# Start-up and tail of the pre-LN GNN kernel: first loads and first adjacency tile split into chunks, first-quad VectorE order, and a finer-grained last output block

A Trainium2 kernel in raw Bass, reviewed for correctness before it was run.

## The reference

~~~python
import numpy as np
import jax
import jax.numpy as jnp
def _softmax(x, axis=-1):
    return jax.nn.softmax(x, axis=axis)
def _gelu(x):
    return jax.nn.gelu(x, approximate=True)
def _silu(x):
    return jax.nn.silu(x)
def _sigmoid(x):
    return jax.nn.sigmoid(x)
def _layernorm(x, axis=-1, eps=1e-05):
    m = jnp.mean(x, axis=axis, keepdims=True)
    v = jnp.var(x, axis=axis, keepdims=True)
    return (x - m) / jnp.sqrt(v + eps)
def _scatter_add(tgt, idx, src, axis=0):
    return tgt.at[idx].add(src)
def _segment_sum(src, seg, n):
    return jax.ops.segment_sum(src, seg, n)
kernel_name = 'mk_adj_preln_d1_adj_r2_21d00f'
def setup_inputs(seed: int=0):
    np.random.seed(seed)
    _w = jnp.asarray
    def _rec_inputs():
        import jax
        import jax.numpy as jnp
        _gk = jax.random.key(seed)
        x = -0.0002928 + 1 * jax.random.normal(jax.random.fold_in(_gk, 1), (4096, 256), jnp.float32)
        _a = jax.random.bernoulli(jax.random.fold_in(_gk, 2), 0.000488281, (4096, 4096))
        _a = jnp.logical_or(_a, jnp.swapaxes(_a, -1, -2))
        _a = jnp.logical_or(_a, jnp.eye(4096, dtype=bool))
        _af = _a.astype(jnp.float32)
        _af = _af * jax.random.uniform(jax.random.fold_in(_gk, 3), (4096, 4096), jnp.float32, 0.05, 1)
        adj = _af
        return (x, adj)
    x, adj = _rec_inputs()
    def _L0_gnn_setup():
        import jax, jax.numpy as jnp
        import numpy as np
        N_NODES = 4096
        DIM = 256
        key = jax.random.key(seed)
        k1, k2, k3, k4 = jax.random.split(key, 4)
        x = jax.random.normal(k1, (N_NODES, DIM), dtype=jnp.float32)
        adj = jax.random.uniform(k2, (N_NODES, N_NODES), dtype=jnp.float32)
        bound = 1.0 / np.sqrt(DIM)
        W = jax.random.uniform(k3, (DIM, DIM), minval=-bound, maxval=bound, dtype=jnp.float32)
        b = jax.random.uniform(k4, (DIM,), minval=-bound, maxval=bound, dtype=jnp.float32)
        return {'x': x, 'adj': adj, 'W': W, 'b': b}
    _L0_gnn_all = _L0_gnn_setup()
    _L0_gnn_in = {k: v for k, v in _L0_gnn_all.items() if k in ('W', 'b')}
    del _L0_gnn_all
    return {'x': x, 'adj': adj, 'L0_gnn_W': _L0_gnn_in['W'], 'L0_gnn_b': _L0_gnn_in['b']}
def reference(x, adj, L0_gnn_W, L0_gnn_b):
    import jax
    import jax.numpy as jnp
    def _L0_gnn_ref(x, adj, W, b):
        import jax, jax.numpy as jnp
        import numpy as np
        N_NODES = 4096
        DIM = 256
        agg = jnp.matmul(adj, x)
        out = jnp.matmul(agg, W.T) + b
        return jax.nn.relu(out)
    h = jnp.maximum(_layernorm(x, axis=-1), 0.0)
    x = x + _L0_gnn_ref(h, adj, L0_gnn_W, L0_gnn_b)
    return x
_drawn_inputs = setup_inputs
def setup_inputs(seed=0):
    import zlib
    import numpy as np
    out = dict(_drawn_inputs(seed))
    spreads = {}
    factors = {'L0_gnn_b': 2.722}
    for name, (base, spread) in spreads.items():
        noise = np.random.default_rng([zlib.crc32(name.encode()), seed]).standard_normal(out[name].shape)
        drawn = base * np.exp(spread * noise) if base else spread * noise
        out[name] = jnp.asarray(drawn.astype(out[name].dtype))
    for name, factor in factors.items():
        out[name] = (out[name] * factor).astype(out[name].dtype)
    return out
~~~

## The kernel before

This version passed the check below.

~~~python
import concourse.bass as bass
from concourse import mybir
from contextlib import ExitStack
P = 128
def bass_preln_gnn_residual(
    nc: bass.Bass,
    x: bass.AP,
    x_t: bass.AP,
    adj_t: bass.AP,
    w_t: bass.AP,
    b_cols: bass.AP,
    out_t: bass.AP,
):
    fp32 = mybir.dt.float32
    fp32r = mybir.dt.float32r
    ALU = mybir.AluOpType
    ACT = mybir.ActivationFunctionType
    N, D = x.shape
    TILES = N // P
    KB = D // P
    BANK = 512
    CHUNKS = 2
    GW = CHUNKS * BANK
    GROUPS = N // GW
    LAST = GROUPS - 1
    SUMS = KB * CHUNKS
    U = 4
    QUADS = TILES // U
    AHEAD = 2
    EPS = 1e-5
    WARM_UP = 12
    x_v = x.rearrange("(p t) d -> p t d", t=TILES)
    adj_v = adj_t.rearrange("(p t) i -> p t i", t=TILES)
    xt_v = x_t.rearrange("(o p) i -> p o i", p=P)
    out_v = out_t.rearrange("(o p) i -> p o i", p=P)
    wt_v = w_t.rearrange("(k p) o -> p k o", p=P)
    ctx = ExitStack()
    with ctx:
        def sb(name, shape, dt=fp32):
            return ctx.enter_context(nc.sbuf_tensor(name, shape, dt))
        def sem(name):
            return ctx.enter_context(nc.semaphore(name))
        x_sb = sb("x_sb", [P, TILES, D])
        w_sb = sb("w_sb", [P, KB, D])
        w_hi = sb("w_hi", [P, KB, D], fp32r)
        w_lo = sb("w_lo", [P, KB, D], fp32r)
        b_sb = sb("b_sb", [P, KB])
        minus_half = sb("minus_half", [P, 1])
        eps_d = sb("eps_d", [P, 1])
        total = sb("total", [P, U])
        neg_mean = sb("neg_mean", [P, U])
        squares = sb("squares", [P, U, D])
        square_sum = sb("square_sum", [P, U])
        var_d = sb("var_d", [P, U])
        rstd = sb("rstd", [P, U])
        warm = sb("warm", [P, BANK], mybir.dt.bfloat16)
        centred = sb("centred", [P, U, D])
        h_ring = sb("h_ring", [P, U, 2, D], fp32r)
        h_store = sb("h_store", [P, TILES, 2, D])
        adj_in = sb("adj_in", [P, U, GW])
        adj_hi = sb("adj_hi", [P, U, GW], fp32r)
        adj_lo = sb("adj_lo", [P, U, GW], fp32r)
        agg_hi = sb("agg_hi", [P, KB, GW], fp32r)
        agg_lo = sb("agg_lo", [P, KB, GW], fp32r)
        xt_sb = sb("xt_sb", [P, KB, GW])
        out_sb = sb("out_sb", [P, KB, GW])
        banks = [ctx.enter_context(nc.psum_tensor(f"bank{i}", [P, BANK], fp32)) for i in range(2 * SUMS)]
        s_w = sem("w_landed")
        s_b = sem("b_landed")
        s_x0 = sem("first_x_landed")
        s_x = sem("x_landed")
        s_adj = [sem(f"adj_landed{i}") for i in range(U)]
        s_xt = sem("xt_landed")
        s_const = sem("constants_ready")
        s_warm = sem("warm_ready")
        s_whi = sem("w_hi_made")
        s_wlo = sem("w_lo_made")
        s_total = sem("total_made")
        s_mean = sem("neg_mean_made")
        s_square = sem("square_sum_made")
        s_var = sem("var_d_made")
        s_rstd = sem("rstd_made")
        s_centred = sem("centred_made")
        s_hhi = sem("h_hi_made")
        s_hlo = sem("h_lo_made")
        s_hst = [sem(f"h_stored{k}") for k in range(U)]
        s_hring = sem("h_staged")
        s_hi = sem("adj_hi_made")
        s_lo = sem("adj_lo_made")
        s_pe = sem("tiles_summed")
        s_chunk = sem("last_group_chunks_summed")
        s_ahi = sem("agg_hi_made")
        s_alo = sem("agg_lo_made")
        s_prod = sem("w_products_done")
        s_relu = sem("relu_made")
        s_sum = sem("residual_added")
        s_out = sem("out_stored")
        s_last = [sem(f"out_stored_last{i}") for i in range(SUMS)]
        block = ctx.enter_context(nc.Block())
        def bank(g, block_, c):
            return banks[(g % 2) * SUMS + c * KB + block_]
        GROUP_BANKS = [(c, kb) for c in range(CHUNKS) for kb in range(KB)]
        def chunk(c):
            return slice(c * BANK, (c + 1) * BANK)
        @block.sync
        def _(sp):
            def load_x(q, tiles):
                at = bass.ds(q * U + AHEAD, tiles)
                sp.dma_start(x_sb[:, at, :], x_v[:, at, :]).then_inc(s_x, 16)
            def load_adj(g, q, k, fresh):
                if not fresh:
                    sp.wait_ge(s_hi, g * TILES + (q - 1) * U + k + 1)
                    sp.wait_ge(s_lo, g * TILES + (q - 1) * U + k + 1)
                sp.dma_start(adj_in[:, k, :], adj_v[:, bass.ds(q * U + k, 1), g * GW:(g + 1) * GW]
                             ).then_inc(s_adj[k], 16)
            def keep_h(q, k):
                sp.wait_ge(s_hlo, q * U + k + 1)
                sp.dma_start(h_store[:, bass.ds(q * U + k, 1), :, :], h_ring[:, k, :, :].bitcast(fp32)).then_inc(s_hst[k], 16)
            def quad0(q, x_tiles):
                sp.wait_ge(s_x, 16 * q)
                load_x(q, x_tiles)
                for k in range(U):
                    load_adj(0, q, k, False)
                    keep_h(q - 1, k)
            sp.dma_start(x_sb[:, 0:AHEAD, :], x_v[:, 0:AHEAD, :]).then_inc(s_x0, 16)
            load_adj(0, 0, 0, True)
            load_x(0, U)
            for k in range(1, U):
                load_adj(0, 0, k, True)
            with sp.Fori(1, QUADS - 1) as q:
                quad0(q, U)
            quad0(QUADS - 1, U - AHEAD)
            for k in range(U):
                load_adj(1, 0, k, False)
                keep_h(QUADS - 1, k)
            for g in range(1, GROUPS):
                with sp.Fori(1 if g == 1 else 0, QUADS) as q:
                    for k in range(U):
                        load_adj(g, q, k, False)
            for i, (c, o) in enumerate(GROUP_BANKS):
                sp.wait_ge(s_sum, LAST * SUMS + i + 1)
                at = LAST * GW + c * BANK
                sp.dma_start(out_v[:, o, at:at + BANK], out_sb[:, o, chunk(c)]).then_inc(s_last[i], 16)
            for s in s_last:
                sp.wait_ge(s, 16)
            sp.wait_ge(s_out, 16 * LAST)
        @block.gpsimd
        def _(pool):
            nc.gpsimd.memset(minus_half[:], -0.5).then_inc(s_const, 1)
            nc.gpsimd.memset(eps_d[:], D * EPS).then_inc(s_const, 1)
            pool.dma_start(w_sb[:], wt_v).then_inc(s_w, 16)
            pool.dma_start(b_sb[:], b_cols).then_inc(s_b, 16)
            pool.wait_ge(s_const, 2)
            def root(t, k, fresh):
                pool.wait_ge(s_square, t + 1)
                nc.gpsimd.tensor_tensor(var_d[:, k:k + 1], square_sum[:, k:k + 1], eps_d[:],
                                        ALU.add).then_inc(s_var, 1)
                pool.wait_ge(s_var, t + 1)
                if not fresh:
                    pool.wait_ge(s_hlo, t - U + 1)
                nc.gpsimd.tensor_tensor(rstd[:, k:k + 1], var_d[:, k:k + 1], minus_half[:],
                                        ALU.pow).then_inc(s_rstd, 1)
            for t in range(AHEAD):
                root(t, t, True)
            for k in range(U):
                root(k + AHEAD, (k + AHEAD) % U, k + AHEAD < U)
            with pool.Fori(1, QUADS - 1) as q:
                for k in range(U):
                    root(q * U + k + AHEAD, (k + AHEAD) % U, False)
            for t in range(TILES - U + AHEAD, TILES):
                root(t, t % U, False)
            pool.dma_start(xt_sb[:], xt_v[:, :, 0:GW]).then_inc(s_xt, 16)
            for g in range(LAST):
                pool.wait_ge(s_sum, (g + 1) * SUMS)
                pool.dma_start(out_v[:, :, g * GW:(g + 1) * GW], out_sb[:]).then_inc(s_out, 16)
                pool.dma_start(xt_sb[:], xt_v[:, :, (g + 1) * GW:(g + 2) * GW]).then_inc(s_xt, 16)
        @block.vector
        def _(dve):
            def adj_rest(g, q, k):
                dve.wait_ge(s_hi, g * TILES + q * U + k + 1)
                nc.vector.tensor_tensor(adj_lo[:, k, :], adj_in[:, k, :], adj_hi[:, k, :].bitcast(fp32),
                                        ALU.subtract).then_inc(s_lo, 1)
            def add_up(t, k):
                nc.vector.reduce_sum(total[:, k:k + 1], x_sb[:, bass.ds(t, 1), :],
                                     mybir.AxisListType.XY).then_inc(s_total, 1)
            def centre(t, k, fresh):
                dve.wait_ge(s_total, t + 1)
                if not fresh:
                    dve.wait_ge(s_square, t - U + 1)
                nc.vector.tensor_scalar(neg_mean[:, k:k + 1], total[:, k:k + 1], -1.0 / D, None,
                                        ALU.mult).then_inc(s_mean, 1)
                dve.wait_ge(s_mean, t + 1)
                nc.vector.tensor_scalar(centred[:, k, :], x_sb[:, bass.ds(t, 1), :],
                                        neg_mean[:, k:k + 1], 0.0, ALU.add, ALU.max
                                        ).then_inc(s_centred, 1)
            def h_rest(t, k):
                dve.wait_ge(s_hhi, t + 1)
                nc.vector.scalar_tensor_tensor(out=h_ring[:, k, 1, :], in0=centred[:, k, :],
                                               scalar=rstd[:, k:k + 1],
                                               in1=h_ring[:, k, 0, :].bitcast(fp32),
                                               op0=ALU.mult, op1=ALU.subtract).then_inc(s_hlo, 1)
            def quad0(q, first, last):
                for k in range(U):
                    t = q * U + k
                    ka = (k + AHEAD) % U
                    ahead = not (last and k + AHEAD >= U)
                    adj_rest(0, q, k)
                    if ahead:
                        if k == 0:
                            dve.wait_ge(s_x, 16 * (q + 1))
                        add_up(t + AHEAD, ka)
                    h_rest(t, k)
                    if ahead:
                        centre(t + AHEAD, ka, first and k + AHEAD < U)
            nc.vector.memset(warm[:], 0.0).then_inc(s_warm, 1)
            dve.wait_ge(s_x0, 16)
            for t in range(AHEAD):
                add_up(t, t)
                centre(t, t, True)
            quad0(0, True, False)
            with dve.Fori(1, QUADS - 1) as q:
                quad0(q, False, False)
            quad0(QUADS - 1, False, True)
            dve.wait_ge(s_whi, 1)
            nc.vector.scalar_tensor_tensor(out=w_lo[:], in0=w_sb[:], scalar=D ** 0.5,
                                           in1=w_hi[:].bitcast(fp32),
                                           op0=ALU.mult, op1=ALU.subtract).then_inc(s_wlo, 1)
            def sums_rest(g):
                for i, (c, kb) in enumerate(GROUP_BANKS):
                    dve.wait_ge(s_ahi, g * SUMS + i + 1)
                    nc.vector.tensor_tensor(agg_lo[:, kb, chunk(c)], bank(g, kb, c)[:],
                                            agg_hi[:, kb, chunk(c)].bitcast(fp32),
                                            ALU.subtract).then_inc(s_alo, 1)
            def add_residual(g):
                dve.wait_ge(s_xt, 16 * (g + 1))
                for i, (c, o) in enumerate(GROUP_BANKS):
                    dve.wait_ge(s_relu, g * SUMS + i + 1)
                    nc.vector.tensor_tensor(out_sb[:, o, chunk(c)], out_sb[:, o, chunk(c)],
                                            xt_sb[:, o, chunk(c)], ALU.add).then_inc(s_sum, 1)
            for g in range(1, GROUPS):
                for k in range(U):
                    adj_rest(g, 0, k)
                sums_rest(g - 1)
                for k in range(U):
                    adj_rest(g, 1, k)
                add_residual(g - 1)
                with dve.Fori(2, QUADS) as q:
                    for k in range(U):
                        adj_rest(g, q, k)
            sums_rest(LAST)
            add_residual(LAST)
        @block.scalar
        def _(act):
            def adj_rounded(g, q, k, fresh):
                n = g * TILES + q * U + k
                act.wait_ge(s_adj[k], 16 * (g * QUADS + q + 1))
                if not fresh:
                    act.wait_ge(s_pe, n - U + 1)
                nc.scalar.activation(adj_hi[:, k, :], adj_in[:, k, :], ACT.Copy).then_inc(s_hi, 1)
            def square_up(t, k, fresh):
                act.wait_ge(s_mean, t + 1)
                if not fresh:
                    act.wait_ge(s_rstd, t - U + 1)
                nc.scalar.activation(squares[:, k, :], x_sb[:, bass.ds(t, 1), :], ACT.Square,
                                     bias=neg_mean[:, k:k + 1], accum_out=square_sum[:, k:k + 1]
                                     ).then_inc(s_square, 1)
            def h_rounded(q, k, fresh):
                t = q * U + k
                act.wait_ge(s_rstd, t + 1)
                if not fresh:
                    act.wait_ge(s_pe, t - U + 1)
                    act.wait_ge(s_hst[k], 16 * q)
                act.wait_ge(s_centred, t + 1)
                nc.scalar.activation(h_ring[:, k, 0, :], centred[:, k, :],
                                     ACT.Copy, scale=rstd[:, k:k + 1]).then_inc(s_hhi, 1)
            def stage_h(q, k, fresh):
                if fresh:
                    act.wait_ge(s_hst[k], 16 * QUADS)
                nc.scalar.activation(h_ring[:, k, :, :], h_store[:, bass.ds(q * U + k, 1), :, :],
                                     ACT.Copy).then_inc(s_hring, 1)
            def quad0(q, first, last):
                for k in range(U):
                    adj_rounded(0, q, k, first)
                    h_rounded(q, k, first)
                    if not (last and k + 1 == U):
                        square_up(q * U + k + 1, (k + 1) % U, first and k + 1 < U)
            square_up(0, 0, True)
            quad0(0, True, False)
            with act.Fori(1, QUADS - 1) as q:
                quad0(q, False, False)
            quad0(QUADS - 1, False, True)
            act.wait_ge(s_w, 16)
            nc.scalar.activation(w_hi[:], w_sb[:], ACT.Copy, scale=D ** 0.5).then_inc(s_whi, 1)
            def sums_rounded(g):
                if g >= 1:
                    act.wait_ge(s_prod, g * SUMS)
                if g < LAST:
                    act.wait_ge(s_pe, (g + 1) * TILES)
                for i, (c, kb) in enumerate(GROUP_BANKS):
                    if g == LAST:
                        act.wait_ge(s_chunk, c + 1)
                    nc.scalar.activation(agg_hi[:, kb, chunk(c)], bank(g, kb, c)[:], ACT.Copy
                                         ).then_inc(s_ahi, 1)
            def relu_out(g):
                if g >= 1:
                    act.wait_ge(s_out, 16 * g)
                for i, (c, o) in enumerate(GROUP_BANKS):
                    act.wait_ge(s_prod, g * SUMS + i + 1)
                    nc.scalar.activation(out_sb[:, o, chunk(c)], bank(g, o, c)[:],
                                         ACT.Relu, bias=b_sb[:, o:o + 1]).then_inc(s_relu, 1)
            def quad(g, q, fresh):
                for k in range(U):
                    adj_rounded(g, q, k, False)
                    stage_h(q, k, fresh)
            act.wait_ge(s_b, 16)
            for g in range(1, GROUPS):
                quad(g, 0, g == 1)
                sums_rounded(g - 1)
                quad(g, 1, False)
                relu_out(g - 1)
                with act.Fori(2, QUADS) as q:
                    quad(g, q, False)
            sums_rounded(LAST)
            relu_out(LAST)
        @block.tensor
        def _(pe):
            PASSES = ((0, 0), (0, 1), (1, 0))
            adj_parts = (adj_hi, adj_lo)
            def sum_chunks(g, q, k, chunks, start, arrived):
                n = g * TILES + q * U + k
                for kb in range(KB):
                    for hp, ap in PASSES:
                        if kb == 0 and not arrived:
                            if (hp, ap) == (0, 0):
                                if g == 0:
                                    pe.wait_ge(s_hhi, n + 1)
                                else:
                                    pe.wait_ge(s_hring, n - TILES + 1)
                                pe.wait_ge(s_hi, n + 1)
                            elif ap == 1:
                                pe.wait_ge(s_lo, n + 1)
                            elif g == 0:
                                pe.wait_ge(s_hlo, n + 1)
                        for c in chunks:
                            last = nc.tensor.matmul(bank(g, kb, c)[:], h_ring[:, k, hp, kb * P:(kb + 1) * P],
                                                    adj_parts[ap][:, k, chunk(c)],
                                                    start=start and (hp, ap) == (0, 0),
                                                    stop=(hp == 1), skip_group_check=True)
                return last
            def quad(g, q, first):
                for k in range(U):
                    sum_chunks(g, q, k, range(CHUNKS), first and k == 0, False).then_inc(s_pe, 1)
            def last_quad():
                for c in range(CHUNKS):
                    for k in range(U):
                        last = sum_chunks(LAST, QUADS - 1, k, [c], False, c > 0)
                    last.then_inc(s_chunk, 1)
            def w_product(g):
                for c in range(CHUNKS):
                    pe.wait_ge(s_alo, g * SUMS + (c + 1) * KB)
                    for o in range(KB):
                        for kb in range(KB):
                            for wp, ap in PASSES:
                                last = nc.tensor.matmul(bank(g, o, c)[:],
                                                        (w_hi, w_lo)[wp][:, kb, o * P:(o + 1) * P],
                                                        (agg_hi, agg_lo)[ap][:, kb, chunk(c)],
                                                        start=(kb == 0 and (wp, ap) == (0, 0)),
                                                        stop=(kb == KB - 1 and wp == 1))
                        last.then_inc(s_prod, 1)
            pe.wait_ge(s_warm, 1)
            for _ in range(WARM_UP):
                nc.tensor.matmul(bank(1, 0, 0)[:], warm[:, 0:P], warm[:], start=True, stop=True)
            quad(0, 0, True)
            with pe.Fori(1, QUADS) as q:
                quad(0, q, False)
            pe.wait_ge(s_wlo, 1)
            for g in range(1, GROUPS):
                if g >= 2:
                    pe.wait_ge(s_relu, (g - 1) * SUMS)
                quad(g, 0, True)
                w_product(g - 1)
                with pe.Fori(1, QUADS if g < LAST else QUADS - 1) as q:
                    quad(g, q, False)
            last_quad()
            w_product(LAST)
def kernel(x, adj, L0_gnn_W, L0_gnn_b):
    import numpy as np
    import concourse.bacc as bacc
    from concourse.bass_utils import run_bass_kernel_spmd
    x, adj, w, b = (np.asarray(a) for a in (x, adj, L0_gnn_W, L0_gnn_b))
    nodes, features = x.shape
    arrays = {
        "x_dram": np.ascontiguousarray(x),
        "x_t_dram": np.ascontiguousarray(x.T),
        "adj_t_dram": np.ascontiguousarray(adj.T),
        "w_t_dram": np.ascontiguousarray(w.T),
        "b_cols_dram": np.ascontiguousarray(b.reshape(features // P, P).T),
    }
    nc = bacc.Bacc("TRN2", target_bir_lowering=False, num_devices=1)
    args = [nc.dram_tensor(name, a.shape, mybir.dt.from_np(a.dtype), kind="ExternalInput").ap()
            for name, a in arrays.items()]
    out_t = nc.dram_tensor("out_t_dram", (features, nodes), mybir.dt.float32, kind="ExternalOutput").ap()
    bass_preln_gnn_residual(nc, *args, out_t)
    r = run_bass_kernel_spmd(nc, [arrays], core_ids=[0])
    return np.ascontiguousarray(r.results[0]["out_t_dram"].T)
~~~

## The change

The change shortens the two ends of the pipeline. At the start, the first two x tiles and the two halves of the first adjacency tile arrive by separate DMAs with their own semaphores. ScalarE can then round each half as it lands, and VectorE makes the first h remainders before it turns to later tiles. At the end, the last 512-column output block of the last group is handled as two 256-column pieces. The second piece is accumulated in an idle bank of the other parity, so its matmuls overlap the ReLU, residual add and store of the first.

~~~diff
--- before.py
+++ after.py
@@ -66,11 +66,12 @@
         out_sb = sb("out_sb", [P, KB, GW])
         banks = [ctx.enter_context(nc.psum_tensor(f"bank{i}", [P, BANK], fp32)) for i in range(2 * SUMS)]
         s_w = sem("w_landed")
         s_b = sem("b_landed")
-        s_x0 = sem("first_x_landed")
+        s_x0 = [sem(f"first_x_landed{t}") for t in range(AHEAD)]
         s_x = sem("x_landed")
         s_adj = [sem(f"adj_landed{i}") for i in range(U)]
+        s_adj0 = [sem(f"first_adj_landed{c}") for c in range(CHUNKS)]
         s_xt = sem("xt_landed")
         s_const = sem("constants_ready")
         s_warm = sem("warm_ready")
         s_whi = sem("w_hi_made")
@@ -85,8 +86,9 @@
         s_hlo = sem("h_lo_made")
         s_hst = [sem(f"h_stored{k}") for k in range(U)]
         s_hring = sem("h_staged")
         s_hi = sem("adj_hi_made")
+        s_hi0 = sem("first_adj_hi_chunks_made")
         s_lo = sem("adj_lo_made")
         s_pe = sem("tiles_summed")
         s_chunk = sem("last_group_chunks_summed")
         s_ahi = sem("agg_hi_made")
@@ -94,15 +96,25 @@
         s_prod = sem("w_products_done")
         s_relu = sem("relu_made")
         s_sum = sem("residual_added")
         s_out = sem("out_stored")
-        s_last = [sem(f"out_stored_last{i}") for i in range(SUMS)]
+        s_last = [sem(f"out_stored_last{i}") for i in range(SUMS + 1)]
         block = ctx.enter_context(nc.Block())
         def bank(g, block_, c):
             return banks[(g % 2) * SUMS + c * KB + block_]
         GROUP_BANKS = [(c, kb) for c in range(CHUNKS) for kb in range(KB)]
         def chunk(c):
             return slice(c * BANK, (c + 1) * BANK)
+        def pieces(g):
+            whole = [(c, o, 0, BANK) for c, o in GROUP_BANKS]
+            if g < LAST:
+                return whole
+            c, o, _, _ = whole.pop()
+            return whole + [(c, o, 0, BANK // 2), (c, o, BANK // 2, BANK)]
+        def within(c, a, b):
+            return slice(c * BANK + a, c * BANK + b)
+        def product(g, c, o, a, b):
+            return bank(g if a == 0 else g + 1, o, c)[:, a:b]
         @block.sync
         def _(sp):
             def load_x(q, tiles):
                 at = bass.ds(q * U + AHEAD, tiles)
@@ -121,12 +133,16 @@
                 load_x(q, x_tiles)
                 for k in range(U):
                     load_adj(0, q, k, False)
                     keep_h(q - 1, k)
-            sp.dma_start(x_sb[:, 0:AHEAD, :], x_v[:, 0:AHEAD, :]).then_inc(s_x0, 16)
-            load_adj(0, 0, 0, True)
+            for i in range(max(AHEAD, CHUNKS)):
+                if i < AHEAD:
+                    sp.dma_start(x_sb[:, i, :], x_v[:, i, :]).then_inc(s_x0[i], 16)
+                if i < CHUNKS:
+                    sp.dma_start(adj_in[:, 0, chunk(i)], adj_v[:, 0, chunk(i)]).then_inc(s_adj0[i], 16)
+            load_adj(0, 0, 1, True)
             load_x(0, U)
-            for k in range(1, U):
+            for k in range(2, U):
                 load_adj(0, 0, k, True)
             with sp.Fori(1, QUADS - 1) as q:
                 quad0(q, U)
             quad0(QUADS - 1, U - AHEAD)
@@ -136,12 +152,12 @@
             for g in range(1, GROUPS):
                 with sp.Fori(1 if g == 1 else 0, QUADS) as q:
                     for k in range(U):
                         load_adj(g, q, k, False)
-            for i, (c, o) in enumerate(GROUP_BANKS):
+            for i, (c, o, a, b) in enumerate(pieces(LAST)):
                 sp.wait_ge(s_sum, LAST * SUMS + i + 1)
                 at = LAST * GW + c * BANK
-                sp.dma_start(out_v[:, o, at:at + BANK], out_sb[:, o, chunk(c)]).then_inc(s_last[i], 16)
+                sp.dma_start(out_v[:, o, at + a:at + b], out_sb[:, o, within(c, a, b)]).then_inc(s_last[i], 16)
             for s in s_last:
                 sp.wait_ge(s, 16)
             sp.wait_ge(s_out, 16 * LAST)
         @block.gpsimd
@@ -204,18 +220,21 @@
                     t = q * U + k
                     ka = (k + AHEAD) % U
                     ahead = not (last and k + AHEAD >= U)
                     adj_rest(0, q, k)
+                    if first:
+                        h_rest(t, k)
                     if ahead:
                         if k == 0:
                             dve.wait_ge(s_x, 16 * (q + 1))
                         add_up(t + AHEAD, ka)
-                    h_rest(t, k)
+                    if not first:
+                        h_rest(t, k)
                     if ahead:
                         centre(t + AHEAD, ka, first and k + AHEAD < U)
             nc.vector.memset(warm[:], 0.0).then_inc(s_warm, 1)
-            dve.wait_ge(s_x0, 16)
             for t in range(AHEAD):
+                dve.wait_ge(s_x0[t], 16)
                 add_up(t, t)
                 centre(t, t, True)
             quad0(0, True, False)
             with dve.Fori(1, QUADS - 1) as q:
@@ -232,12 +251,13 @@
                                             agg_hi[:, kb, chunk(c)].bitcast(fp32),
                                             ALU.subtract).then_inc(s_alo, 1)
             def add_residual(g):
                 dve.wait_ge(s_xt, 16 * (g + 1))
-                for i, (c, o) in enumerate(GROUP_BANKS):
+                for i, (c, o, a, b) in enumerate(pieces(g)):
+                    cols = within(c, a, b)
                     dve.wait_ge(s_relu, g * SUMS + i + 1)
-                    nc.vector.tensor_tensor(out_sb[:, o, chunk(c)], out_sb[:, o, chunk(c)],
-                                            xt_sb[:, o, chunk(c)], ALU.add).then_inc(s_sum, 1)
+                    nc.vector.tensor_tensor(out_sb[:, o, cols], out_sb[:, o, cols],
+                                            xt_sb[:, o, cols], ALU.add).then_inc(s_sum, 1)
             for g in range(1, GROUPS):
                 for k in range(U):
                     adj_rest(g, 0, k)
                 sums_rest(g - 1)
@@ -252,9 +272,9 @@
         @block.scalar
         def _(act):
             def adj_rounded(g, q, k, fresh):
                 n = g * TILES + q * U + k
-                act.wait_ge(s_adj[k], 16 * (g * QUADS + q + 1))
+                act.wait_ge(s_adj[k], 16 * (g * QUADS + q + (k > 0)))
                 if not fresh:
                     act.wait_ge(s_pe, n - U + 1)
                 nc.scalar.activation(adj_hi[:, k, :], adj_in[:, k, :], ACT.Copy).then_inc(s_hi, 1)
             def square_up(t, k, fresh):
@@ -279,9 +299,15 @@
                 nc.scalar.activation(h_ring[:, k, :, :], h_store[:, bass.ds(q * U + k, 1), :, :],
                                      ACT.Copy).then_inc(s_hring, 1)
             def quad0(q, first, last):
                 for k in range(U):
-                    adj_rounded(0, q, k, first)
+                    if first and k == 0:
+                        for c in range(CHUNKS):
+                            act.wait_ge(s_adj0[c], 16)
+                            done = nc.scalar.activation(adj_hi[:, 0, chunk(c)], adj_in[:, 0, chunk(c)], ACT.Copy)
+                            done.then_inc(s_hi if c == CHUNKS - 1 else s_hi0, 1)
+                    else:
+                        adj_rounded(0, q, k, first)
                     h_rounded(q, k, first)
                     if not (last and k + 1 == U):
                         square_up(q * U + k + 1, (k + 1) % U, first and k + 1 < U)
             square_up(0, 0, True)
@@ -303,11 +329,11 @@
                                          ).then_inc(s_ahi, 1)
             def relu_out(g):
                 if g >= 1:
                     act.wait_ge(s_out, 16 * g)
-                for i, (c, o) in enumerate(GROUP_BANKS):
+                for i, (c, o, a, b) in enumerate(pieces(g)):
                     act.wait_ge(s_prod, g * SUMS + i + 1)
-                    nc.scalar.activation(out_sb[:, o, chunk(c)], bank(g, o, c)[:],
+                    nc.scalar.activation(out_sb[:, o, within(c, a, b)], product(g, c, o, a, b),
                                          ACT.Relu, bias=b_sb[:, o:o + 1]).then_inc(s_relu, 1)
             def quad(g, q, fresh):
                 for k in range(U):
                     adj_rounded(g, q, k, False)
@@ -327,22 +353,29 @@
             PASSES = ((0, 0), (0, 1), (1, 0))
             adj_parts = (adj_hi, adj_lo)
             def sum_chunks(g, q, k, chunks, start, arrived):
                 n = g * TILES + q * U + k
+                first = g == 0 and start
                 for kb in range(KB):
                     for hp, ap in PASSES:
                         if kb == 0 and not arrived:
                             if (hp, ap) == (0, 0):
                                 if g == 0:
                                     pe.wait_ge(s_hhi, n + 1)
                                 else:
                                     pe.wait_ge(s_hring, n - TILES + 1)
-                                pe.wait_ge(s_hi, n + 1)
+                                if not first:
+                                    pe.wait_ge(s_hi, n + 1)
                             elif ap == 1:
                                 pe.wait_ge(s_lo, n + 1)
                             elif g == 0:
                                 pe.wait_ge(s_hlo, n + 1)
                         for c in chunks:
+                            if first and kb == 0 and (hp, ap) == (0, 0):
+                                if c < CHUNKS - 1:
+                                    pe.wait_ge(s_hi0, c + 1)
+                                else:
+                                    pe.wait_ge(s_hi, 1)
                             last = nc.tensor.matmul(bank(g, kb, c)[:], h_ring[:, k, hp, kb * P:(kb + 1) * P],
                                                     adj_parts[ap][:, k, chunk(c)],
                                                     start=start and (hp, ap) == (0, 0),
                                                     stop=(hp == 1), skip_group_check=True)
@@ -355,19 +388,20 @@
                     for k in range(U):
                         last = sum_chunks(LAST, QUADS - 1, k, [c], False, c > 0)
                     last.then_inc(s_chunk, 1)
             def w_product(g):
-                for c in range(CHUNKS):
+                for c, o, a, b in pieces(g):
                     pe.wait_ge(s_alo, g * SUMS + (c + 1) * KB)
-                    for o in range(KB):
-                        for kb in range(KB):
-                            for wp, ap in PASSES:
-                                last = nc.tensor.matmul(bank(g, o, c)[:],
-                                                        (w_hi, w_lo)[wp][:, kb, o * P:(o + 1) * P],
-                                                        (agg_hi, agg_lo)[ap][:, kb, chunk(c)],
-                                                        start=(kb == 0 and (wp, ap) == (0, 0)),
-                                                        stop=(kb == KB - 1 and wp == 1))
-                        last.then_inc(s_prod, 1)
+                    if a > 0:
+                        pe.wait_ge(s_relu, g * SUMS)
+                    for kb in range(KB):
+                        for wp, ap in PASSES:
+                            last = nc.tensor.matmul(product(g, c, o, a, b),
+                                                    (w_hi, w_lo)[wp][:, kb, o * P:(o + 1) * P],
+                                                    (agg_hi, agg_lo)[ap][:, kb, within(c, a, b)],
+                                                    start=(kb == 0 and (wp, ap) == (0, 0)),
+                                                    stop=(kb == KB - 1 and wp == 1))
+                    last.then_inc(s_prod, 1)
             pe.wait_ge(s_warm, 1)
             for _ in range(WARM_UP):
                 nc.tensor.matmul(bank(1, 0, 0)[:], warm[:, 0:P], warm[:], start=True, stop=True)
             quad(0, 0, True)
~~~

## The check

The check is the build for the chip, then a run in the instruction-level simulator with its race detector on. The run must end, and the outputs must be finite and agree with the reference within bounds. The ways it can end:

A. it passes
B. a data race: two accesses to the same memory (SBUF, PSUM or DRAM) that nothing orders, a PSUM bank conflict among them
C. a semaphore race: a wait that different increments can meet, or an increment or clear that is not ordered with a wait and can change what the wait sees
D. deadlock or hang: instructions wait on each other for ever, whether the build finds the cycle, the simulator stops, or the run times out
E. NaN or inf turns up in an output or on the way
F. wrong values: finite, but they differ from the reference by more than the check allows
G. a read of memory that was never written or still holds another tile's data, or an access out of bounds
H. the build refuses the kernel: no space, an operand or instruction that the hardware rules do not allow, or a check of the builder such as low-precision accumulation
I. the chip stops the program with an error

## The review, before the run

Constants: TILES=32, U=4, QUADS=8, GROUPS=4, LAST=3, SUMS=4, CHUNKS=KB=AHEAD=2.

**Second half in another bank.** This is the riskiest part. `product(3,1,1,256,512)` is `bank(4,1,1)`, which is `banks[3]`.
- Its last users are `w_product(2)` on PE, `sums_rounded(2)` and `sums_rest(2)` before that, and `relu_out(2)` on ACT.
- `pe.wait_ge(s_relu, g * SUMS)` waits for 12, which is all of groups 0 to 2. ACT issues `relu_out(2)` before `sums_rounded(LAST)`, so this wait cannot block.
- The first half is in `banks[7]`. ACT reads it while PE writes `banks[3]`, so there is no bank conflict.
- Each half has its own `start` and `stop`. `start` clears written-bits across a bank, and no live data shares either bank: the sums in `banks[7]` have been read, because `s_alo >= 16` is awaited.
- The matmul uses columns `within(1,a,b)` of agg and writes columns a:b of the bank. ReLU, residual and store use the same slices.

**Counts at the tail.**
- `pieces(3)` has five entries, so `s_prod`, `s_relu` and `s_sum` each end at 17.
- ACT, DVE and SP wait for 12+i+1 with i up to 4. `s_last` has five semaphores.
- For g<3 there are still four pieces in `GROUP_BANKS` order, so waits on multiples of `SUMS` are unchanged. Pool's `s_sum` waits are 4, 8 and 12.
- In `w_product` the wait is now repeated for each piece with the same value, which is harmless.

**Counts on `s_adj[0]`.** The first tile no longer increments it. Load (g,q) is therefore increment number 8g+q, and ACT waits `16 * (g * QUADS + q + (k > 0))`.
- At (0,1) ACT waits for 16 after one load. At (1,0) it waits for 128 after 7+1 loads.
- Slots 1 to 3 keep the +1. `load_adj(0, 0, 1, True)` and `range(2, U)` still load each of them once.
- Inside the `Fori`, the sum adds a Python bool to the loop value. A bool is an int, so only an unusual type check would refuse it.

**First adjacency tile.** This place deserves the least trust. ACT waits `s_adj0[c]` before each half, then increments `s_hi0` for chunk 0 and `s_hi` for chunk 1.
- PE waits `s_hi0 >= 1` for c=0 and `s_hi >= 1` for c=1. `first` is true only for g=0, q=0, k=0.
- DVE's `adj_rest(0,0,0)` and the reload `load_adj(0,1,0)` wait only on `s_hi >= 1` (the reload also on `s_lo`). They rely on the chunk 0 copy finishing before chunk 1 on the same engine.
- ScalarE is a strict FIFO. The older counted waits, such as `s_ahi` and `s_hi` with several copies queued, already need in-order completion.
- DVE's reads of `adj_in` follow both DMAs through ACT's two waits.
- `s_hi` still counts 32 per group.

**First x tiles.** DVE waits `s_x0[t]` before `add_up(t)`. ACT's `square_up(t)` comes after `s_mean >= t+1`, so it also follows the landing. Indexing with an int gives [128,256] on both sides of the DMA.

**VectorE order in the first quad.** `h_rest(t)` now precedes `add_up(t+2)` and `centre(t+2)`.
- `h_rest(0)` needs `s_hhi` 1, then rstd 1, square 1 and mean 1; the last three are produced before the quad. `h_rest(1)` needs `centre(1)`, which is also earlier.
- `h_rest(2)` needs `square_up(2)`, hence `centre(2)`, issued at k=0. `h_rest(3)` needs `centre(3)`, issued at k=1.
- ACT's `square_up(4)` needs `centre(4)`, issued at k=2.
- No cycle appears, and SP's opening DMAs wait on nothing. `centred` and `neg_mean` are reused no earlier than before.

**Space, legality and numerics.** No new SBUF or PSUM is allocated, and there are only a few more semaphores. The 256-column fp32 output starts 1024 bytes into a bank and stays within it. The arithmetic and the passes are the same.

Chances: A 92, B 3, C 1, D 1, E 0.5, F 1, G 0.5, H 1, I 0.

Forecast: A.

## The result

The version passed the check.

## An earlier try

An earlier version of this change failed with a data race:

~~~text
PsumBankConflict: PSUM bank conflict (core 0): Activation READ(bank7) and the earlier PE WRITE(bank7) both use PSUM bank 7, partitions 0-31, and nothing orders them: the earlier instruction is PE instruction #1650 and engine Activation is only synchronized with PE instructions through #1644. Two engines may not access one 2048-byte PSUM bank within the same 32-partition quadrant at the same time, reads included and whether or not their bytes overlap (here partitions 0-127 on PE and 0-127 on Activation): the bank is one single-ported RAM per partition and the hardware does not arbitrate. On trn2 the NEFF runs to completion and NRT reports TRAINIUM_NC_ERROR_TYPE_PSUM_COLLISION (NRT_EXEC_COMPLETED_WITH_ERR, code 1004), a colliding read can return corrupted data and a colliding Activation or DVE write is mostly dropped; measured for every pairing of a PE write, an Activation read or write and a DVE read or write in one block, clean across quadrants and across banks. Order the two with a semaphore wait, or put them on different banks. (neuron-cc's scheduler fences such pairs, in a pass concourse does not run; Tile serializes the accesses to each PSUM bank.)
[cut]
~~~

From that version to this one:

~~~diff
--- before.py
+++ after.py
@@ -112,6 +112,8 @@
             return whole + [(c, o, 0, BANK // 2), (c, o, BANK // 2, BANK)]
         def within(c, a, b):
             return slice(c * BANK + a, c * BANK + b)
+        def product(g, c, o, a, b):
+            return bank(g if a == 0 else g + 1, o, c)[:, a:b]
         @block.sync
         def _(sp):
             def load_x(q, tiles):
@@ -330,7 +332,7 @@
                     act.wait_ge(s_out, 16 * g)
                 for i, (c, o, a, b) in enumerate(pieces(g)):
                     act.wait_ge(s_prod, g * SUMS + i + 1)
-                    nc.scalar.activation(out_sb[:, o, within(c, a, b)], bank(g, o, c)[:, a:b],
+                    nc.scalar.activation(out_sb[:, o, within(c, a, b)], product(g, c, o, a, b),
                                          ACT.Relu, bias=b_sb[:, o:o + 1]).then_inc(s_relu, 1)
             def quad(g, q, fresh):
                 for k in range(U):
@@ -389,9 +391,11 @@
             def w_product(g):
                 for c, o, a, b in pieces(g):
                     pe.wait_ge(s_alo, g * SUMS + (c + 1) * KB)
+                    if a > 0:
+                        pe.wait_ge(s_relu, g * SUMS)
                     for kb in range(KB):
                         for wp, ap in PASSES:
-                            last = nc.tensor.matmul(bank(g, o, c)[:, a:b],
+                            last = nc.tensor.matmul(product(g, c, o, a, b),
                                                     (w_hi, w_lo)[wp][:, kb, o * P:(o + 1) * P],
                                                     (agg_hi, agg_lo)[ap][:, kb, within(c, a, b)],
                                                     start=(kb == 0 and (wp, ap) == (0, 0)),
~~~

## Which parts matter

Each of these was run through the same check:

- the change without its part at lines 339 to 369 (from `pe.wait_ge(s_hi, n + 1)`) of the kernel before: deadlocked ("DeadlockException: Deadlock detected! / simulate(): machine quiescent with 7 timeline(s) still parked — deadlock: /   core 0 I-1423: parked on SemWait { wait: SyncWait { sync_type: semaphore, id: 136, ant_name: Some("w_products_done"), wait_mode: sem_ge_imm, wait_value: Some(17), wait_reg: None }, receive_overhead_ns: 8 }")

## Why

The riskiest change is the last output block, because it lets ScalarE evacuate one half while TensorE computes the other.

**Bank split.** An earlier try failed exactly here. There, both halves of piece (c=1, o=1) went to `bank(g, o, c)[:, a:b]`, which for g=3 is index 4 + 1·2 + 1 = 7.
- The message names an Activation read and a PE write of bank 7 that nothing orders.
- ScalarE was synchronised with PE only through #1644, and the conflicting PE instruction is #1650. The gap of six fits the KB × len(PASSES) = 6 matmuls of one piece. On that reading, ScalarE had waited for the first half's product, and nothing ordered its read against the second half's matmuls, which wrote the other columns of the same bank.
- Disjoint columns do not help: the rule is per bank and 32-partition quadrant, as the message and the Trainium skill's PSUM page both say.

The passing version sends the second half through `bank(g if a == 0 else g + 1, o, c)[:, a:b]`, which is `banks[3]`. The product pieces of group 3 then use banks 4, 5, 6, 7 and 3. In `relu_out(LAST)` ScalarE therefore reads no bank that a later product piece still writes. PE and ScalarE call the same `product` helper, so they cannot pick different banks.

**Bank 3 is free.** Its last reader is `relu_out(2)`, whose fourth increment makes `s_relu` 12. PE waits `pe.wait_ge(s_relu, g * SUMS)`, which is 12. The code also orders this by another route:
- `add_residual(2)` on VectorE waits for `s_relu` 12;
- VectorE then runs `sums_rest(LAST)`;
- PE waits for the resulting `s_alo` of 16.

The explicit wait therefore looks redundant. Leaving out that line alone was not run.

**Counts at the tail.** `pieces(3)` has five entries, so `s_prod`, `s_relu` and `s_sum` end at 3·4 + 5 = 17. The run without the TensorE part shows what a mismatch does. The last code of the tensor block, the old `w_product(LAST)`, brings `s_prod` only to 16 and nothing follows it. The last trip of `relu_out(LAST)`, at the end of the scalar block, waits for 17. No remaining instruction supplies it, and the tool reports an instruction parked on a wait for `w_products_done` to reach 17.

**First adjacency tile.**
- PE takes chunk 0 after `pe.wait_ge(s_hi0, c + 1)` and chunk 1 after `pe.wait_ge(s_hi, 1)`.
- VectorE's `adj_rest(0, 0, 0)` waits only on `s_hi`, which the second half's copy raises, and the reload of slot 0 waits on `s_hi` and `s_lo`; neither waits on `s_hi0`. They rely on ScalarE finishing its two copies in order; the race detector accepted this.

**Slot 0 counts.** The opening loads no longer raise `s_adj[0]`, so load (g, q) is increment number 8g + q. The wait is `16 * (g * QUADS + q + (k > 0))`. Keeping the old +1 for slot 0 would make ScalarE wait for 32 at q=1 with one counted load. The next load, at q=2, itself waits for `s_hi` 5, so the two would wait on each other (not run).

**VectorE order in the first quad.** `h_rest(t)` now comes before `add_up` and `centre` of tile t+2. `h_rest(2)` needs `centre(2)`, issued at k=0. `h_rest(3)` needs `centre(3)`, issued at k=1. No cycle arises.

**Not settled.** The left-out part spans both `sum_chunks` and `w_product`, and the hang shows only the `w_product` count. No run isolates the split opening loads, the chunked waits or the VectorE order, and none measures time saved.

## On a chip

No chip run is shown. The bank placement and the full 16-count waits follow rules that the skill pages report as measured on trn2. Still open is whether the second copy's `s_hi` increment always implies that the first copy's data in `adj_hi` is visible to VectorE: the code relies on it, and the skill's strict FIFO for ScalarE's queue supports the order without testing this case.

## The review in hindsight

The forecast was right. The deciding step was computing bank numbers for both halves: "The first half is in `banks[7]`. ACT reads it while PE writes `banks[3]`, so there is no bank conflict." That is the very pair on which the earlier try failed. The tail count, "`s_prod`, `s_relu` and `s_sum` each end at 17", is the number on which the run without the TensorE part hung.

There is one real flaw. The review called the second half "the riskiest part" and then gave "This place deserves the least trust" to the first adjacency tile. The earlier try and the left-out run both point to the tail. A smaller gap: it showed that the `s_relu` wait cannot block, but did not state that the `s_alo` wait before it already implies it, for instance through `add_residual(2)`.

## What to carry to other kernels

When an output block is split so that one engine drains a piece while TensorE still computes the next, give the pieces different PSUM banks; disjoint columns of one bank still conflict. Then check that every earlier access to the borrowed bank by another engine is ordered before the new write. When the number of pieces changes, recount every semaphore along the chain, since a producer left at a lower old count leaves the consumer waiting for ever.
